# A change to a kernel

A Trainium2 kernel in Tile for eight cores. Each change is traced through the code before it is run; then its result is given, and at the end why.

## The inputs

From the reference program:

~~~python
kernel_name = 'mk_seq_postln_d1_jaxref_r8_fe6ef7'
_drawn_inputs = setup_float32
def setup_float32(seed: int=0):
    np.random.seed(seed)
    _w = jnp.asarray
    def _L0_attn_setup():
        import jax, jax.numpy as jnp
        import numpy as np
        D = 128
        H = 16
        DH = D // H
        key = jax.random.key(0)
        ks = jax.random.split(key, 7)
        s = 0.02
        return {'z': jax.random.normal(ks[0], (8, 128, D), dtype=jnp.float32), 'ln_w': jnp.ones((D,), dtype=jnp.float32), 'ln_b': jnp.zeros((D,), dtype=jnp.float32), 'W_qkv': jax.random.normal(ks[1], (D, 3 * D), dtype=jnp.float32) * s, 'b_qkv': jnp.zeros((3 * D,), dtype=jnp.float32), 'W_proj': jax.random.normal(ks[2], (D, D), dtype=jnp.float32) * s, 'b_proj': jnp.zeros((D,), dtype=jnp.float32)}
    _L0_attn_in = _L0_attn_setup()
    def _L0_ffn_setup():
        import jax, jax.numpy as jnp
        import numpy as np
        D = 128
        N_EXP = 8
        TOP_K = 1
        key = jax.random.key(0)
        ks = jax.random.split(key, 7)
        s = 0.02
        return {'x': jax.random.normal(ks[0], (4, 256, D), jnp.float32), 'gate_w': jax.random.normal(ks[1], (D, N_EXP), jnp.float32) * s, 'gate_b': jnp.zeros((N_EXP,), jnp.float32), 'w1': jax.random.normal(ks[2], (N_EXP, D, 4 * D), jnp.float32) * s, 'b1': jnp.zeros((N_EXP, 4 * D), jnp.float32), 'w2': jax.random.normal(ks[3], (N_EXP, 4 * D, D), jnp.float32) * s, 'b2': jnp.zeros((N_EXP, D), jnp.float32)}
    _L0_ffn_in = _L0_ffn_setup()
    _d = {'L0_attn_z': _L0_attn_in['z'], 'L0_attn_ln_w': _L0_attn_in['ln_w'], 'L0_attn_ln_b': _L0_attn_in['ln_b'], 'L0_attn_W_qkv': _L0_attn_in['W_qkv'], 'L0_attn_b_qkv': _L0_attn_in['b_qkv'], 'L0_attn_W_proj': _L0_attn_in['W_proj'], 'L0_attn_b_proj': _L0_attn_in['b_proj'], 'L0_ffn_gate_w': _L0_ffn_in['gate_w'], 'L0_ffn_gate_b': _L0_ffn_in['gate_b'], 'L0_ffn_w1': _L0_ffn_in['w1'], 'L0_ffn_b1': _L0_ffn_in['b1'], 'L0_ffn_w2': _L0_ffn_in['w2'], 'L0_ffn_b2': _L0_ffn_in['b2']}
    _x0 = _d['L0_attn_z']
    _d['L0_attn_z'] = jax.random.normal(jax.random.fold_in(jax.random.key(0), 1), (8, 512, 128), dtype=_x0.dtype)
    del _x0
    return _d
def setup_float32(seed=0):
    import zlib
    import numpy as np
    out = dict(_drawn_inputs(seed))
    spreads = {'L0_attn_ln_w': (1.0, 0.6),
     'L0_attn_ln_b': (0.0, 0.8),
     'L0_attn_b_qkv': (0.0, 0.665),
     'L0_attn_b_proj': (0.0, 0.1),
     'L0_ffn_gate_b': (0.0, 0.5),
     'L0_ffn_b1': (0.0, 0.8),
     'L0_ffn_b2': (0.0, 0.474)}
    factors = {'L0_attn_W_qkv': 8.0,
     'L0_attn_W_proj': 4.265,
     'L0_ffn_gate_w': 3.063,
     'L0_ffn_w1': 5.991,
     'L0_ffn_w2': 5.461}
    for name, (base, spread) in spreads.items():
        noise = np.random.default_rng([zlib.crc32(name.encode()), seed]).standard_normal(out[name].shape)
        drawn = base * np.exp(spread * noise) if base else spread * noise
        out[name] = jnp.asarray(drawn.astype(out[name].dtype))
    for name, factor in factors.items():
        out[name] = (out[name] * factor).astype(out[name].dtype)
    return out
def setup_inputs():
    return {k: jnp.asarray(v).astype(jnp.bfloat16) for k, v in setup_float32(0).items()}
~~~

## The kernel

This version passes the check below.

~~~python
import functools
import numpy as np
from concourse import bass
from concourse import mybir
from concourse.masks import make_identity
from concourse.libnrt import ArmIdentity
from concourse.kernels.custom_comms.operand import get_peer_info
dt = mybir.dt
AF = mybir.ActivationFunctionType
ALU = mybir.AluOpType
AX = mybir.AxisListType
ALPHA = 1.5
SUM_LO, SUM_HI = 1e-19, 1e19
SCALE = 8 ** -0.5
NWARM = 12
def input_shard_spec():
    return {"L0_attn_z": (("core_a", "core_b", "hbm"), None, None)}
def kernel(tc, ins, outs):
    nc = tc.nc
    f32, f32r, bf16 = dt.float32, dt.float32r, dt.bfloat16
    z = ins["L0_attn_z"]
    out = outs[0]
    with (
        tc.sbuf_pool(name="c", bufs=1) as cp,
        tc.sbuf_pool(name="w", bufs=2) as wp,
        tc.sbuf_pool(name="pp", bufs=7) as pp,
        tc.tile_pool(name="dr", bufs=1, space=bass.MemoryType.DRAM) as dp,
        tc.psum_pool(name="psA", bufs=1) as psA,
        tc.psum_pool(name="psM", bufs=1) as psM,
    ):
        P = {"a": [psA], "m": [psM]}
        turn = {"a": 0, "m": 0}
        opened = []
        def open_pool(name, bufs):
            pool = tc.psum_pool(name=name, bufs=bufs)
            opened.append(pool)
            return pool.__enter__()
        def single(k, name, shape, dtype):
            pool = P[k][turn[k] % len(P[k])]
            turn[k] += 1
            return pool.tile(list(shape), dtype, name=name, tag=k)
        def stile(name, shape=(128, 2, 512), dtype=f32):
            return P["s"].tile(list(shape), dtype, name=name, tag="s")
        def mtile(name, shape=(128, 512), dtype=f32):
            return single("m", name, shape, dtype)
        def atile(name):
            return single("a", name, (128, 512), f32)
        def regroup():
            opened.pop().__exit__(None, None, None)
            P["s"] = open_pool("psS2", 2)
            P["a"].append(open_pool("psA2", 1))
            P["m"].append(open_pool("psM2", 1))
            turn.update(a=1, m=1)
        P["s"] = open_pool("psS", 3)
        with tc.manual_schedule():
            body(tc, nc, ins, out, z, cp, wp, pp, dp, stile, mtile, atile, regroup)
        while opened:
            opened.pop().__exit__(None, None, None)
def body(tc, nc, ins, out, z, cp, wp, pp, dp, stile, mtile_, atile, regroup):
    alt = []
    def mtile(name, shape=(128, 512), dtype=dt.float32):
        return (alt[0] if alt else mtile_)(name, shape, dtype)
    f32, f32r, bf16 = dt.float32, dt.float32r, dt.bfloat16
    g_ = nc.gpsimd
    v_ = nc.vector
    a_ = nc.scalar
    pe = nc.tensor
    zt = cp.tile([128, 4, 128], bf16, name="zt")
    zr = z[0].rearrange("(p b) d -> p b d", b=4)
    nc.sync.dma_start(out=zt[:, 0:2], in_=zr[:, 0:2])
    a_.dma_start(out=zt[:, 2:4], in_=zr[:, 2:4])
    wqkv = cp.tile([128, 384], bf16, name="wqkv")
    a_.dma_start(out=wqkv[:], in_=ins["L0_attn_W_qkv"][:, :])
    a_.preload_act_table_set("natural_log_exp_and_others")
    lnc = cp.tile([128, 2], bf16, name="lnc")
    nc.sync.dma_start(out=lnc[:, 0:1], in_=ins["L0_attn_ln_w"][:].rearrange("(p o) -> p o", o=1))
    nc.sync.dma_start(out=lnc[:, 1:2], in_=ins["L0_attn_ln_b"][:].rearrange("(p o) -> p o", o=1))
    rows = cp.tile([1, 512], bf16, name="rows")
    nc.sync.dma_start(out=rows[:, 0:384], in_=ins["L0_attn_b_qkv"][:].rearrange("(o n) -> o n", o=1))
    mk = np.zeros((128, 16), np.float32)
    p = np.arange(128)
    r = p % 4
    mk[:, 0] = (r == 1)
    mk[:, 1] = np.where(r == 3, 0.0, -3.0e38)
    mk[:, 2] = (r != 3)
    mk[:, 3] = (r == 2)
    mk[:, 4] = (r == 3)
    mk[:, 5:13] = np.arange(8, 0, -1)
    mk[:, 13] = np.where(r == 3, -2.0, 1.0)
    mkd = nc.inline_tensor(mk, name="mk")
    mks = cp.tile([128, 16], f32, name="mks")
    nc.sync.dma_start(out=mks[:], in_=mkd[:, :])
    negw = mks[:, 5:13]
    nc.sync.dma_start(out=rows[:, 384:512], in_=ins["L0_attn_b_proj"][:].rearrange("(o n) -> o n", o=1))
    grow = cp.tile([1, 8], bf16, name="grow")
    nc.sync.dma_start(out=grow[:], in_=ins["L0_ffn_gate_b"][:].rearrange("(o n) -> o n", o=1))
    wpj = cp.tile([128, 128], bf16, name="wpj")
    nc.sync.dma_start(out=wpj[:], in_=ins["L0_attn_W_proj"][:, :])
    gw = cp.tile([128, 8], bf16, name="gw")
    nc.sync.dma_start(out=gw[:], in_=ins["L0_ffn_gate_w"][:, :])
    b1 = cp.tile([8, 512], bf16, name="b1")
    nc.sync.dma_start(out=b1[:], in_=ins["L0_ffn_b1"][:, :])
    b2 = cp.tile([8, 128], bf16, name="b2")
    nc.sync.dma_start(out=b2[:], in_=ins["L0_ffn_b2"][:, :])
    w1 = cp.tile([128, 8, 512], bf16, name="w1")
    nc.sync.dma_start(out=w1[:], in_=ins["L0_ffn_w1"][:, :, :].rearrange("e d f -> d e f"))
    w2 = cp.tile([128, 8, 4, 128], bf16, name="w2")
    nc.sync.dma_start(out=w2[:], in_=ins["L0_ffn_w2"][:, :, :].rearrange("e (c p) d -> p e c d", p=128))
    wu = cp.tile([128, 512], bf16, name="wu")
    v_.memset(wu[:], 0.0)
    eps_t = cp.tile([128, 1], f32, name="eps_t")
    v_.memset(eps_t[:], 1e-5)
    ones_b = cp.tile([1, 128], bf16, name="ones_b")
    v_.memset(ones_b[:], 1.0)
    ones_r = cp.tile([128, 2], f32r, name="ones_r")
    v_.memset(ones_r[:].bitcast(f32), 1.0)
    idf = cp.tile([128, 128], f32, name="idf")
    make_identity(nc, idf[:])
    wps = atile("wps")
    def warm(n):
        for _ in range(4 * n):
            pe.matmul(wps[:, 0:128], lhsT=wu[:, 0:128], rhs=wu[:, 0:128], start=True, stop=True)
    warm(NWARM)
    bq = cp.tile([1, 8, 8, 4], bf16, name="bq")
    wq = cp.tile([128, 8, 8, 4], bf16, name="wq")
    wk = cp.tile([128, 8, 8, 4], bf16, name="wk")
    def spread(eng, dst, src, P):
        eng.tensor_copy(
            dst[:], src.rearrange("p (h d) -> p h d", d=8).unsqueeze(3).broadcast_to([P, 8, 8, 4]))
    vpad = cp.tile([128, 8, 8, 136], f32r, name="vpad")
    def vpad_init(b, eng=g_):
        c = 64 if b % 2 == 0 else 0
        eng.memset(vpad[:, b].bitcast(f32), 0.0)
        eng.memset(vpad[:, b, :, c:c + 8].bitcast(f32), 1.0)
    vpad_init(0)
    vpad_init(1, v_)
    spread(g_, bq, rows[:, 0:64], 1)
    def rstd(rs, var, scale=1.0):
        lv = wp.tile(list(rs.shape), f32, name="lv")
        a_.activation(lv[:], var, AF.Ln, bias=eps_t[:, 0:1], scale=scale)
        a_.activation(rs, lv[:], AF.Exp, scale=-0.5)
    st = cp.tile([128, 4, 6], f32, name="st")
    mv = cp.tile([128, 4, 2], f32, name="mv")
    rs = cp.tile([128, 4], f32, name="rs")
    for b in range(4):
        v_.bn_stats(st[:, b, :], zt[:, b, :])
    for b in range(4):
        v_.bn_aggr(mv[:, b, :], st[:, b, :])
    rstd(rs[:], mv[:, :, 1])
    spread(v_, wk, wqkv[:, 128:192], 128)
    spread(v_, wq, wqkv[:, 0:64], 128)
    wsq = cp.tile([128, 3, 128], bf16, name="wsq")
    wk2 = wk[:].rearrange("p h d r -> p (h d r)")
    g_.tensor_tensor(wsq[:, 0:2].rearrange("p g c -> p (g c)"), wk2, wk2, op=ALU.mult)
    g_.tensor_tensor(wsq[:, 2], wqkv[:, 128:256], wqkv[:, 128:256], op=ALU.mult)
    for b in (2, 4, 6):
        vpad_init(b)
    lnf = cp.tile([128, 2], f32, name="lnf")
    v_.tensor_copy(lnf[:], lnc[:])
    lw2 = cp.tile([128, 1], bf16, name="lw2")
    v_.tensor_tensor(lw2[:], lnf[:, 0:1], lnf[:, 0:1], op=ALU.mult)
    nmr = cp.tile([128, 4], f32, name="nmr")
    v_.scalar_tensor_tensor(nmr[:], mv[:, :, 0], -1.0, rs[:], op0=ALU.mult, op1=ALU.mult)
    zh = cp.tile([128, 4, 128], f32, name="zh")
    znh = cp.tile([128, 512], bf16, name="znh")
    znl = cp.tile([128, 512], bf16, name="znl")
    H2 = [slice(0, 256), slice(256, 512)]
    zps = [mtile("zps0"), atile("zps1")]
    for b in range(4):
        if b % 2 == 0:
            v_.tensor_scalar(zh[:, b, :], zt[:, b, :], mv[:, b, 0:1], rs[:, b:b + 1],
                             op0=ALU.subtract, op1=ALU.mult)
        else:
            a_.activation(zh[:, b, :], zt[:, b, :], AF.Identity, bias=nmr[:, b:b + 1], scale=rs[:, b:b + 1])
    kq = cp.tile([128, 4, 2, 512], bf16, name="kq")
    ka, qa = kq[:, :, 0], kq[:, :, 1]
    bqs = cp.tile([128, 3], f32, name="bqs")
    ksd = cp.tile([128, 3], f32, name="ksd")
    kad = cp.tile([128, 2], f32, name="kad")
    def lw(w_, g):
        return w_[:].rearrange("p h d r -> p (h d r)")[:, 128 * g:128 * g + 128]
    def qk_one(w_, g, t):
        pe.matmul(t[:], lhsT=lw(w_, g), rhs=znh[:], start=True, stop=False)
        pe.matmul(t[:], lhsT=lw(w_, g), rhs=znl[:], start=False, stop=True)
        return t
    def qk_compact(cs, t):
        pe.matmul(t, lhsT=wqkv[:, cs], rhs=znh[:], start=True, stop=False)
        pe.matmul(t, lhsT=wqkv[:, cs], rhs=znl[:], start=False, stop=True)
    src = cp.tile([128, 6, 512], bf16, name="src")
    KLO, KHI, QHI, QLO, KRG, QRE = range(6)
    def compact_k(kt):
        g_.tensor_scalar(src[:, KRG], ksd[:, 2:3].broadcast_to([128, 512]), -2.0, None, op0=ALU.mult)
        v_.tensor_copy(src[:, KHI], kt[:])
        v_.tensor_tensor(src[:, KLO], kt[:], src[:, KHI], op=ALU.subtract)
    def compact_q(qt):
        v_.tensor_copy(src[:, QHI], qt[:])
        v_.tensor_tensor(src[:, QLO], qt[:], src[:, QHI], op=ALU.subtract)
        v_.tensor_scalar(src[:, QRE], qt[:], 0.0, None, op0=ALU.max)
        for g in (2, 3):
            for r, (a, b) in enumerate(((KHI, QHI), (KHI, QLO), (KLO, QHI), (KRG, QRE))):
                nc.sync.dma_start(out=kq[:].rearrange("(x r) g i q -> r x g i q", r=4)[r, :, g],
                                  in_=src[32 * g:32 * g + 32, a:b + 1:b - a, :])
    bps = stile("bps")[:, 0, :]
    for i in range(3):
        wq_, wb_ = (lw(wq, i), lw(bq, i)) if i < 2 else (wqkv[:, 0:128], rows[:, 0:128])
        pe.matmul(bps[:, i:i + 1], lhsT=wq_, rhs=lnc[:, 1:2], start=True, stop=False)
        pe.matmul(bps[:, i:i + 1], lhsT=wb_, rhs=ones_b[:, 0:1], start=False, stop=True)
        pe.matmul(bps[:, 4 + i:5 + i], lhsT=wsq[:, i, :], rhs=lw2[:], start=True, stop=True)
    lks = cp.tile([128, 3], f32, name="lks")
    a_.activation(lks[:], bps[:, 4:7], AF.Ln, bias=eps_t[:, 0:1], scale=ALPHA * ALPHA)
    a_.activation(ksd[:], lks[:], AF.Exp, scale=0.5)
    for b in range(4):
        pe.transpose(zps[b // 2][:, 128 * (b % 2):128 * (b % 2) + 128], zh[:, b, :], idf[:])
    v_.tensor_scalar(bqs[:], bps[:, 0:3], SCALE, None, op0=ALU.mult)
    v_.tensor_scalar(kad[:], ksd[:, 0:2], mks[:, 13:14], None, op0=ALU.mult)
    kq0 = [stile("kq0"), stile("kq1")]
    for h in range(2):
        t = H2[h]
        a_.activation(znh[:, t], zps[h][:, 0:256], AF.Copy, scale=lnf[:, 0:1])
        v_.scalar_tensor_tensor(znl[:, t], zps[h][:, 0:256], lnf[:, 0:1], znh[:, t], op0=ALU.mult, op1=ALU.subtract)
        for zz in (znh, znl):
            for i, w_ in enumerate((wk, wq)):
                pe.matmul(kq0[h][:, i, 0:256], lhsT=lw(w_, 0), rhs=zz[:, t], start=(zz is znh), stop=(zz is znl))
    kt = wp.tile([128, 512], f32, name="kt")
    qt = wp.tile([128, 512], f32, name="qt")
    kh = wp.tile([128, 512], bf16, name="kh")
    qh = wp.tile([128, 512], bf16, name="qh")
    def a_kt(h):
        a_.activation(kt[:, H2[h]], kq0[h][:, 0, 0:256], AF.Identity, bias=kad[:, 0:1], scale=mks[:, 2:3])
    def a_qt(h):
        a_.activation(qt[:, H2[h]], kq0[h][:, 1, 0:256], AF.Identity, bias=bqs[:, 0:1], scale=SCALE)
        a_.activation(qh[:, H2[h]], qt[:, H2[h]], AF.Copy, scale=mks[:, 0:1])
    def v_ka(h):
        t = H2[h]
        v_.tensor_scalar(kh[:, t], kt[:, t], mks[:, 3:4], None, op0=ALU.mult)
        v_.tensor_tensor(ka[:, 0, t], kt[:, t], kh[:, t], op=ALU.subtract)
    def v_qa(h):
        t = H2[h]
        v_.scalar_tensor_tensor(qa[:, 0, t], qt[:, t], mks[:, 1:2], qh[:, t], op0=ALU.max, op1=ALU.subtract)
    a_kt(0)
    a_qt(0)
    a_qt(1)
    a_kt(1)
    v_ka(0)
    v_qa(0)
    v_qa(1)
    v_ka(1)
    def qk_chain(g, kp, qp):
        kt = wp.tile([128, 512], f32, name="kt")
        qt = wp.tile([128, 512], f32, name="qt")
        kh = wp.tile([128, 512], bf16, name="kh")
        qh = wp.tile([128, 512], bf16, name="qh")
        v_.tensor_scalar(kt[:], kp, mks[:, 2:3], kad[:, g:g + 1], op0=ALU.mult, op1=ALU.add)
        v_.tensor_scalar(kh[:], kt[:], mks[:, 3:4], None, op0=ALU.mult)
        v_.tensor_tensor(ka[:, g, :], kt[:], kh[:], op=ALU.subtract)
        v_.tensor_scalar(qt[:], qp, SCALE, bqs[:, g:g + 1], op0=ALU.mult, op1=ALU.add)
        v_.tensor_scalar(qh[:], qt[:], mks[:, 0:1], None, op0=ALU.mult)
        v_.scalar_tensor_tensor(qa[:, g, :], qt[:], mks[:, 1:2], qh[:], op0=ALU.max, op1=ALU.subtract)
    vps = mtile("vps")
    for b in range(4):
        o = vps[:, 128 * b:128 * b + 128]
        pe.matmul(o, lhsT=znh[:, 128 * b:128 * b + 128], rhs=wqkv[:, 256:384], start=True, stop=False)
        pe.matmul(o, lhsT=znl[:, 128 * b:128 * b + 128], rhs=wqkv[:, 256:384], start=False, stop=True)
    def v_put(hf):
        v_.tensor_copy(
            vpad[:].rearrange("p (b f) h c -> p f b h c", f=2)[:, hf, :, :, 64 * hf:64 * hf + 8],
            vps[:].rearrange("p (b f h d) -> p f b h d", f=2, h=8, d=8)[:, hf])
    v_put(0)
    kqc = stile("kqc")
    qk_compact(slice(0, 128), kqc[:, 1, :])
    qk_compact(slice(128, 256), kqc[:, 0, :])
    kp1 = qk_one(wk, 1, atile("kp1"))
    ktc = wp.tile([128, 512], f32, name="kt")
    qtc = wp.tile([128, 512], f32, name="qt")
    a_.activation(qtc[:], kqc[:, 1, :], AF.Identity, bias=bqs[:, 2:3], scale=SCALE)
    a_.activation(ktc[:], kqc[:, 0, :], AF.Identity, bias=ksd[:, 2:3])
    for b in (3, 5, 7):
        vpad_init(b)
    wpf = cp.tile([128, 128], f32, name="wpf")
    wpc = cp.tile([128, 128], f32, name="wpc")
    bcs = cp.tile([128, 128], f32, name="bcs")
    gbs = cp.tile([128, 8], f32, name="gbs")
    gwf = cp.tile([128, 8], f32, name="gwf")
    base = cp.tile([128, 4, 128], f32, name="base")
    baseT = cp.tile([128, 512], f32, name="baseT")
    idb = cp.tile([128, 128], bf16, name="idb")
    wm = cp.tile([128, 2], f32, name="wm")
    vbc = cp.tile([128, 128], f32, name="vbc")
    for dst, srct in ((wpf, wpj), (gwf, gw), (idb, idf)):
        g_.tensor_copy(dst[:], srct[:])
    for b in range(4):
        g_.tensor_scalar(base[:, b, :], zt[:, b, :], mv[:, b, 0:1], 2.0, op0=ALU.subtract, op1=ALU.mult)
    def prep_a():
        bp = mtile("bp")
        pe.matmul(bp[:, 0:1], lhsT=wqkv[:, 256:384], rhs=lnc[:, 1:2], start=True, stop=False)
        pe.matmul(bp[:, 0:1], lhsT=rows[:, 256:384], rhs=ones_b[:, 0:1], start=False, stop=True)
        v_.tensor_copy(vbc[:], bp[:, 0:1].broadcast_to([128, 128]))
        v_.tensor_reduce(wm[:, 0:1], wpf[:], axis=AX.X, op=ALU.add)
        v_.tensor_scalar(wm[:, 0:1], wm[:, 0:1], 1.0 / 128, None, op0=ALU.mult)
        v_.tensor_scalar(wpc[:], wpf[:], wm[:, 0:1], None, op0=ALU.subtract)
    def prep_b():
        bp2 = mtile("bp2")
        pe.matmul(bp2[:, 0:128], lhsT=vbc[:], rhs=wpf[:], start=True, stop=False)
        pe.matmul(bp2[:, 0:128], lhsT=ones_b[:], rhs=rows[:, 384:512], start=False, stop=True)
        pe.matmul(bp2[:, 128:136], lhsT=ones_b[:], rhs=grow[:], start=True, stop=True)
        v_.tensor_copy(gbs[:], bp2[:, 128:136])
        v_.tensor_reduce(wm[:, 1:2], bp2[:, 0:128], axis=AX.X, op=ALU.add)
        v_.tensor_scalar(wm[:, 1:2], wm[:, 1:2], 1.0 / 128, None, op0=ALU.mult)
        v_.tensor_scalar(bcs[:], bp2[:, 0:128], wm[:, 1:2], None, op0=ALU.subtract)
        for b in range(4):
            g_.tensor_tensor(base[:, b, :], base[:, b, :], bcs[:], op=ALU.add)
    def prep_c():
        bt = mtile("bt")
        for b in range(4):
            pe.transpose(bt[:, 128 * b:128 * b + 128], base[:, b, :], idf[:])
        v_.tensor_copy(baseT[:], bt[:])
    ms = cp.tile([128, 512], f32, name="ms")
    rr = cp.tile([128, 512], f32, name="rr")
    def norm0(av0, h):
        t = H2[h]
        v_.reciprocal(rr[0:64, t], av0[64:128, t])
        v_.tensor_tensor(ms[0:64, t], av0[0:64, t], rr[0:64, t], op=ALU.mult)
    lr = cp.tile([64, 512], f32, name="lr")
    xT = cp.tile([128, 512], f32, name="xT")
    sq = cp.tile([128, 512], f32r, name="sq")
    rs2 = cp.tile([128, 4], f32, name="rs2")
    rb = cp.tile([128, 4], bf16, name="rb")
    lg = cp.tile([128, 4, 8], f32, name="lg")
    lm = cp.tile([128, 4], f32, name="lm")
    eq = cp.tile([128, 4, 8], f32, name="eq")
    em = cp.tile([128, 4], f32, name="em")
    sel = cp.tile([128, 4, 8], bf16, name="sel")
    ex = cp.tile([128, 4, 8], f32, name="ex")
    es = cp.tile([128, 4], f32, name="es")
    pb = cp.tile([128, 4], f32, name="pb")
    xn = cp.tile([128, 512], bf16, name="xn")
    selT = cp.tile([8, 512], bf16, name="selT")
    sm = cp.tile([128, 2, 8, 256], bf16, name="sm")
    xe = cp.tile([128, 2, 8, 256], bf16, name="xe")
    hh = cp.tile([128, 2, 4, 256], bf16, name="hh")
    hm = cp.tile([128, 2, 8, 4, 256], bf16, name="hm")
    x = cp.tile([128, 4, 128], f32, name="x")
    x2 = cp.tile([128, 4, 128], f32, name="x2")
    st3 = cp.tile([128, 4, 6], f32, name="st3")
    mv3 = cp.tile([128, 4, 2], f32, name="mv3")
    rs3 = cp.tile([128, 4], f32, name="rs3")
    mine = cp.tile([128, 4, 128], bf16, name="mine")
    nh = cp.tile([128, 4], f32, name="nh")
    md = dp.tile([8, 256], bf16, name="md")
    v_.memset(nh[:], -0.5)
    T = {}
    def n1(h, av1):
        t = H2[h]
        a_.activation(lr[:, t], av1[0:64, 0:256], AF.Ln)
        a_.activation(rr[64:128, t], lr[:, t], AF.Exp, scale=-1.0)
        v_.tensor_tensor(ms[64:128, t], av1[64:128, 0:256], rr[64:128, t], op=ALU.mult)
    def n2(h, make=mtile):
        t = H2[h]
        pT = make("pT")
        pe.matmul(pT[:, 0:256], lhsT=wpc[:], rhs=ms[:, t], start=True, stop=True)
        v_.tensor_tensor(xT[:, t], pT[:, 0:256], baseT[:, t], op=ALU.add)
    def n3(h, again=False, fill=(), mid=None):
        fill = list(fill)
        t = H2[h]
        v_.tensor_tensor(sq[:, t], xT[:, t], xT[:, t], op=ALU.mult)
        if mid:
            mid()
        def between():
            if fill:
                fill.pop(0)()
        gps = T["g", h] if again else mtile("gps")
        T["g", h] = gps
        for b in range(2):
            tb = slice(256 * h + 128 * b, 256 * h + 128 * b + 128)
            pe.matmul(gps[:, 16 * b:16 * b + 8], lhsT=xT[:, tb], rhs=gwf[:], start=True, stop=True)
            between()
        for b in range(2):
            tb = slice(256 * h + 128 * b, 256 * h + 128 * b + 128)
            pe.matmul(gps[:, 16 * b + 8:16 * b + 10], lhsT=sq[:, tb], rhs=ones_r[:], start=True, stop=True)
            between()
        while fill:
            between()
    def b8(ap):
        return ap.unsqueeze(2).broadcast_to([128, 2, 8])
    def n4a(h, on_act):
        bs = slice(2 * h, 2 * h + 2)
        gv = T["g", h][:, 0:32].rearrange("p (b e) -> p b e", e=16)
        if on_act:
            rstd(rs2[:, bs], gv[:, :, 8], scale=1.0 / 128)
        else:
            ve = wp.tile([128, 2], f32, name="ve")
            v_.tensor_scalar(ve[:], gv[:, :, 8], 1.0 / 128, 1e-5, op0=ALU.mult, op1=ALU.add)
            g_.tensor_tensor(rs2[:, bs], ve[:], nh[:, bs], op=ALU.pow)
    def n4b(h):
        bs = slice(2 * h, 2 * h + 2)
        gv = T["g", h][:, 0:32].rearrange("p (b e) -> p b e", e=16)
        for b in range(2 * h, 2 * h + 2):
            v_.scalar_tensor_tensor(lg[:, b], gv[:, b - 2 * h, 0:8], rs2[:, b:b + 1], gbs[:],
                                    op0=ALU.mult, op1=ALU.add)
        v_.tensor_copy(rb[:, bs], rs2[:, bs])
        v_.tensor_reduce(lm[:, bs], lg[:, bs], axis=AX.X, op=ALU.max)
        for b in range(2 * h, 2 * h + 2):
            v_.scalar_tensor_tensor(eq[:, b], lg[:, b], lm[:, b:b + 1], negw, op0=ALU.is_ge, op1=ALU.mult)
        v_.tensor_reduce(em[:, bs], eq[:, bs], axis=AX.X, op=ALU.max)
        v_.tensor_tensor(sel[:, bs], eq[:, bs], b8(em[:, bs]), op=ALU.is_equal)
        v_.tensor_tensor(ex[:, bs], lg[:, bs], b8(lm[:, bs]), op=ALU.subtract)
    def n5(h):
        t = H2[h]
        rbp = mtile("rbp")
        for b in range(2):
            pe.matmul(rbp[:, 128 * b:128 * b + 128],
                      lhsT=rb[:, 2 * h + b:2 * h + b + 1].broadcast_to([128, 128]), rhs=idb[:],
                      start=True, stop=True)
        v_.tensor_tensor(xn[:, t], rbp[:, 0:256], xT[:, t], op=ALU.mult)
    SB = {}
    def n6p(h, ep, tile=None):
        sb = mtile("sb")[:] if tile is None else tile
        SB[h, ep] = sb
        for e in range(2):
            for b in range(2):
                pe.matmul(sb[:, 256 * e + 128 * b:256 * e + 128 * b + 128],
                          lhsT=sel[:, 2 * h + b, 2 * ep + e:2 * ep + e + 1].broadcast_to([128, 128]), rhs=idb[:],
                          start=True, stop=True)
    def n6c(h, ep, on_act):
        sv = SB[h, ep].rearrange("p (e t) -> p e t", e=2)
        if on_act:
            a_.copy(sm[:, h, 2 * ep:2 * ep + 2, :], sv)
        else:
            v_.tensor_copy(sm[:, h, 2 * ep:2 * ep + 2, :], sv)
    def n6x(h, ep):
        es_ = slice(2 * ep, 2 * ep + 2)
        xb = xn[:, H2[h]].unsqueeze(1).broadcast_to([128, 2, 256])
        v_.tensor_tensor(xe[:, h, es_, :], sm[:, h, es_, :], xb, op=ALU.mult)
    def n6d(h, ep):
        xb = xn[:, H2[h]].unsqueeze(1).broadcast_to([128, 2, 256])
        v_.tensor_tensor(xe[:, h, 2 * ep:2 * ep + 2, :], SB[h, ep].rearrange("p (e t) -> p e t", e=2), xb, op=ALU.mult)
    def n7(h, on_act):
        stp = mtile("stp", (8, 256), bf16)
        for b in range(2):
            pe.transpose(stp[:, 128 * b:128 * b + 128], sel[:, 2 * h + b, :], idb[:])
        return functools.partial(a_.copy if on_act else v_.tensor_copy, selT[:, H2[h]], stp[:])
    def l1_mms(h, c2, es_):
        def mm(e, c):
            f = 128 * (2 * c2 + c)
            pe.matmul(T["h", h, c2][:, 256 * c:256 * c + 256], lhsT=w1[:, e, f:f + 128], rhs=xe[:, h, e, :],
                      start=(e == 0 and c == 0), stop=False)
        return [functools.partial(mm, e, c) for e in es_ for c in range(2)]
    def l1(h, c2, es_):
        for mm in l1_mms(h, c2, es_):
            mm()
    def l1_end(h, c2):
        for c in range(2):
            f = 128 * (2 * c2 + c)
            pe.matmul(T["h", h, c2][:, 256 * c:256 * c + 256], lhsT=b1[:, f:f + 128], rhs=selT[:, H2[h]],
                      start=False, stop=(c == 1))
        a_.activation(hh[:, h, 2 * c2:2 * c2 + 2, :].rearrange("p c t -> p (c t)"), T["h", h, c2][:], AF.Gelu)
    def xback(h):
        xps = mtile("xps")
        for b in range(2):
            k = 2 * h + b
            pe.transpose(xps[:, 128 * b:128 * b + 128], xT[:, 128 * k:128 * k + 128], idf[:])
        for b in range(2):
            k = 2 * h + b
            a_.activation(x[:, k, :], xps[:, 128 * b:128 * b + 128], AF.Copy, scale=rs2[:, k:k + 1])
    def prob_a(h):
        bs = slice(2 * h, 2 * h + 2)
        a_.activation(ex[:, bs], ex[:, bs], AF.Exp)
    def prob_b(h):
        bs = slice(2 * h, 2 * h + 2)
        v_.tensor_reduce(es[:, bs], ex[:, bs], axis=AX.X, op=ALU.add)
        v_.reciprocal(pb[:, bs], es[:, bs])
    def l2_start(h):
        if h == 0:
            yt = stile("yt")
            T["y", 0], T["y", 1] = yt[:, 0, :], yt[:, 1, :]
        else:
            T["y", 2], T["y", 3] = atile("yp")[:], stile("yt")[:, 0, :]
        for b in range(2):
            k = 2 * h + b
            yp = T["y", k]
            pe.matmul(yp[:, 0:128], lhsT=selT[:, 128 * k:128 * k + 128], rhs=b2[:], start=True, stop=False)
    PE_LAST = 7
    EORD = (0, 1, 2, 3, 5, 6, 4, 7)
    def l2_mask(h, c2, e):
        eng = g_ if e in (4, 7) else v_
        cs = slice(2 * c2, 2 * c2 + 2)
        eng.tensor_tensor(hm[:, h, e, cs, :], hh[:, h, cs, :],
                          sm[:, h, e, :].unsqueeze(1).broadcast_to([128, 2, 256]), op=ALU.mult)
    def l2_mm(h, c2, e, bs=(0, 1)):
        for c in (2 * c2, 2 * c2 + 1):
            for b in bs:
                pe.matmul(T["y", 2 * h + b][:, 0:128], lhsT=hm[:, h, e, c, 128 * b:128 * b + 128],
                          rhs=w2[:, e, c, :], start=False, stop=(c == 3 and e == PE_LAST))
    def fin(k, on_act):
        v_.scalar_tensor_tensor(x2[:, k, :], T["y", k][:, 0:128], pb[:, k:k + 1], x[:, k, :], op0=ALU.mult, op1=ALU.add)
        v_.bn_stats(st3[:, k, :], x2[:, k, :])
        v_.bn_aggr(mv3[:, k, :], st3[:, k, :])
        r3 = rs3[:, k:k + 1]
        if not on_act:
            v_.tensor_scalar(r3, mv3[:, k, 1:2], 1e-5, None, op0=ALU.add)
            g_.tensor_tensor(r3, r3, nh[:, 0:1], op=ALU.pow)
    def fin2(k):
        v_.tensor_scalar(mine[:, k, :], x2[:, k, :], mv3[:, k, 0:1], rs3[:, k:k + 1],
                         op0=ALU.subtract, op1=ALU.mult)
    tiles = []
    for g in range(2):
        for hp in range(2):
            for kb in range(4):
                tiles.append((None, g, hp, kb))
    for h in range(2):
        for g in (2, 3):
            for hp in range(2):
                for kp in range(2):
                    tiles.append((h, g, hp, kp))
    NT = len(tiles)
    S = {}
    av = {}
    def emit_s(t):
        h, g, hp, k = tiles[t]
        S[t] = stile("s")
        if h is None:
            todo = [(jj, slice(0, 512), k, slice(0, 512)) for jj in range(2)]
        else:
            todo = [(jj, slice(256 * i, 256 * i + 256), 2 * k + i, H2[h]) for i in range(2) for jj in range(2)]
        for jj, o, kb, qs in todo:
            j = 2 * hp + jj
            pe.matmul(S[t][:, jj, o], lhsT=ka[32 * j:32 * j + 32, g, 128 * kb:128 * kb + 128],
                      rhs=qa[32 * j:32 * j + 32, g, qs], start=True, stop=True, tile_position=(32 * j, 0))
    def av_mms(t, pt):
        h, g, hp, k = tiles[t]
        first = t in (0, 16, 24)
        last = t in (15, 23, 31)
        if first:
            av[h] = mtile_("av0") if h == 0 else atile(f"av{h}")
        hf = g // 2
        n = 512 if h is None else 256
        todo = [(jj, slice(0, 512), k) for jj in range(2)] if h is None else \
            [(jj, slice(256 * i, 256 * i + 256), 2 * k + i) for jj in range(2) for i in range(2)]
        def mm(i, jj, o, kb):
            h8 = (4 * g + 2 * hp + jj) % 8
            pe.matmul(av[h][:, 0:n],
                      lhsT=vpad[:, 2 * kb + hf].rearrange("p h c -> p (h c)")[:, 128 * h8:128 * h8 + 128],
                      rhs=pt[:, jj, o], start=(first and i == 0), stop=(last and i == len(todo) - 1))
        return [functools.partial(mm, i, *x_) for i, x_ in enumerate(todo)]
    def emit_av(t, pt):
        for mm in av_mms(t, pt):
            mm()
    hooks = {
        0: [lambda: qk_chain(1, kp1[:], qp1[:])],
        1: [lambda: compact_k(ktc), lambda: compact_q(qtc)],
        8: [prep_a],
        10: [prep_b],
        14: [prep_c],
        17: [lambda: norm0(av[None], 0)],
        19: [lambda: norm0(av[None], 1)],
        26: [lambda: n1(0, av[0]), lambda: n2(0)],
        28: [lambda: n4b(0), lambda: guard(0)],
        30: [lambda: n5(0)],
    }
    pre = {
        28: [lambda: n3(0), lambda: n4a(0, False)],
    }
    good = cp.tile([128, 2, 512], bf16, name="good")
    flg = cp.tile([128, 1], bf16, name="flg")
    flag = cp.tile([1, 1], dt.int32, name="flag")
    ones_c = cp.tile([128, 1], bf16, name="ones_c")
    v_.memset(ones_c[:], 1.0)
    def guard(h):
        t = H2[h]
        g_.tensor_scalar(good[:, 0, t], rr[:, t], SUM_LO, None, op0=ALU.is_ge)
        g_.tensor_scalar(good[:, 1, t], rr[:, t], SUM_HI, None, op0=ALU.is_le)
    def guard_p():
        cnt = T["cnt"] = stile("cnt")[:, 0, :]
        for b in range(4):
            for i in range(2):
                pe.matmul(cnt[:, 0:1], lhsT=good[:, i, 128 * b:128 * b + 128], rhs=ones_c[:],
                          start=(b + i == 0), stop=(b + i == 4))
    def flag_p():
        v_.tensor_scalar(flg[:], T["cnt"][:, 0:1], 1023.5, None, op0=ALU.is_ge)
    def guard_q():
        cnt = T["cnt"]
        pe.matmul(cnt[0:1, 8:9], lhsT=flg[:], rhs=ones_c[:], start=True, stop=True)
        v_.tensor_scalar(flag[:], cnt[0:1, 8:9], 127.5, None, op0=ALU.is_lt)
    def redo():
        hints = dict(hint_engines=())
        mxs = cp.tile([128, 16], f32, name="mxs")
        mxr = cp.tile([128, 16], f32, name="mxr")
        part = cp.tile([128, 4, 4, 8, 4], bf16, name="part")
        pt_ = pp.tile([128, 2, 512], f32r, name="pt")
        zc = wu
        vc = pp.tile([128, 2, 512], f32r, name="pt")[:].rearrange("p a b -> p (a b)")
        alt.append(stile)
        qc = wp.tile([128, 512], bf16, name="qh")
        kc = wp.tile([128, 512], bf16, name="kh")
        g_.memset(part[:], 0.0)
        with tc.For_i(0, 4, **hints) as g:
            gs = bass.ds(g, 1)
            qg = qa[:, gs, :].rearrange("p o q -> p (o q)")
            kg = ka[:, gs, :].rearrange("p o q -> p (o q)")
            v_.tensor_scalar(qc[:], qg, mks[:, 2:3], None, op0=ALU.mult)
            v_.tensor_copy(kc[:], kg)
            for qb in range(4):
                for hp in range(2):
                    st_ = stile("smax")
                    for jj in range(2):
                        r_ = slice(64 * hp + 32 * jj, 64 * hp + 32 * jj + 32)
                        pe.matmul(st_[:, jj, :],
                                  lhsT=qc[r_, 128 * qb:128 * qb + 128], rhs=kc[r_, :], start=True, stop=True,
                                  tile_position=(64 * hp + 32 * jj, 0))
                    v_.tensor_reduce(mxs[:, 4 * qb + 2 * hp:4 * qb + 2 * hp + 2], st_[:], axis=AX.X, op=ALU.max)
            v_.tensor_copy(mxr[:], mxs[:])
            mv_ = mxr[:].rearrange("p (b j) -> p b j", j=4)
            for i in range(3):
                v_.tensor_copy(part[:, :, :, i, 3], mv_)
                v_.tensor_tensor(mv_, mv_, part[:, :, :, i, 3], op=ALU.subtract)
            v_.tensor_scalar(kg, kc[:], mks[:, 2:3], mks[:, 4:5], op0=ALU.mult, op1=ALU.subtract)
            tp = mtile("tp", (128, 512), bf16)
            for qb in range(4):
                pe.transpose(tp[:, 128 * qb:128 * qb + 128],
                             part[:, qb].rearrange("p j d r -> p (j d r)"), idb[:])
            v_.tensor_tensor(qg, qc[:], tp[:], op=ALU.add)
        a_.preload_act_table_set("natural_log_exp_and_others")
        acc = mtile_("acc", (128, 512), f32)
        def half(hf, kb):
            v_.tensor_copy(kc[:, 0:256].rearrange("p (g k) -> p g k", g=2),
                           ka[:, 2 * hf:2 * hf + 2, bass.ds(kb * 128, 128)])
            v_.tensor_copy(vc, vpad[:].rearrange("p (k f) h c -> p k f (h c)", f=2)[
                :, bass.ds(kb, 1), hf, 0:1024].rearrange("p o c -> p (o c)"))
            for g in range(2):
                for hp in range(2):
                    st_ = stile("s2")
                    for jj in range(2):
                        r_ = slice(64 * hp + 32 * jj, 64 * hp + 32 * jj + 32)
                        pe.matmul(st_[:, jj, :], lhsT=kc[r_, 128 * g:128 * g + 128], rhs=qa[r_, 2 * hf + g, :],
                                  start=True, stop=True, tile_position=(64 * hp + 32 * jj, 0))
                    a_.activation(pt_[:], st_[:], AF.Exp)
                    for jj in range(2):
                        h8 = 4 * g + 2 * hp + jj
                        pe.matmul(acc[:], lhsT=vc[:, 128 * h8:128 * h8 + 128],
                                  rhs=pt_[:, jj, :], start=False, stop=False)
        for hf in range(2):
            pe.matmul(acc[:], lhsT=zc[:, 0:128], rhs=zc[:], start=True, stop=False)
            with tc.For_i(0, 4, **hints) as kb:
                half(hf, kb)
            pe.matmul(acc[:], lhsT=zc[:, 0:128], rhs=zc[:], start=False, stop=True)
            for h in range(2):
                if hf == 0:
                    norm0(acc, h)
                else:
                    n1(h, acc[:, H2[h]])
        for h in range(2):
            n2(h)
            n3(h, h == 1)
            n4a(h, False)
        n4b(0)
        n5(0)
        n7(0, False)()
        for ep in range(4):
            n6p(0, ep)
            n6c(0, ep, False)
            n6x(0, ep)
        prob_a(0)
        a_.preload_act_table(AF.Gelu)
        T["h", 0, 0] = stile("hpr")[:, 0, :]
        l1(0, 0, range(8))
        l1_end(0, 0)
        alt.clear()
    emit_s(0)
    emit_s(1)
    emit_s(2)
    v_put(1)
    qp1 = mtile("qp1")
    for _ in range(8):
        pe.matmul(qp1[:, 0:128], lhsT=wu[:, 0:128], rhs=wu[:, 0:128], start=True, stop=True)
    qk_one(wq, 1, qp1)
    PT = {}
    for t in range(NT):
        PT[t] = pp.tile([128, 2, 512], f32r, name="pt")
        a_.activation(PT[t][:], S[t][:], AF.Exp)
        if t % 2 == 0:
            if 2 < t + 2 < NT:
                emit_s(t + 2)
            if t != 2 and t + 3 < NT:
                emit_s(t + 3)
            for f in pre.get(t, ()):
                f()
            if t > 0:
                emit_av(t - 2, PT[t - 2])
                emit_av(t - 1, PT[t - 1])
            if t == 2:
                emit_s(t + 3)
        for f in hooks.get(t, ()):
            f()
    emit_av(NT - 2, PT[NT - 2])
    emit_av(NT - 1, PT[NT - 1])
    regroup()
    n6p(0, 0, stile("sbt")[:, 0, :])
    n6p(0, 1, atile("sb1")[:])
    n6p(0, 2)
    T["h", 0, 0] = stile("hp")[:, 0, :]
    T["h", 0, 1] = atile("hpa")[:]
    n6d(0, 0)
    n1(1, av[1])
    guard(1)
    n6c(0, 1, True)
    n6x(0, 1)
    n6p(0, 3)
    n6c(0, 2, True)
    n6x(0, 2)
    prob_a(0)
    n6c(0, 3, True)
    n6c(0, 0, True)
    l1(0, 0, (0, 1))
    n2(1, atile)
    n6x(0, 3)
    l1(0, 0, (2, 3, 4))
    guard_p()
    a_.preload_act_table(AF.Gelu)
    n3(1, False, [guard_q, n7(0, False)] + l1_mms(0, 0, (5, 6, 7)), flag_p)
    n4a(1, False)
    l1_end(0, 0)
    bad = nc.values_load(flag[0:1, 0:1], min_val=0, max_val=1)
    with tc.If(bad > 0):
        redo()
    n4b(1)
    l2_mask(0, 0, 4)
    l2_mask(0, 0, 7)
    l2_mask(0, 0, 0)
    l1(0, 1, range(6))
    n5(1)
    l2_mask(0, 0, 1)
    l1(0, 1, (6,))
    n7(1, False)()
    l1(0, 1, (7,))
    l1_end(0, 1)
    nc.sync.dma_start(out=md[:], in_=selT[:, 256:512])
    for ep in range(4):
        eng = nc.sync
        eng.dma_start(out=sm[:, 1, 2 * ep:2 * ep + 2, :],
                      in_=md[2 * ep:2 * ep + 2, :].unsqueeze(0).broadcast_to([128, 2, 256]))
    for e in (2, 3, 5, 6):
        l2_mask(0, 0, e)
    l2_start(0)
    for e in EORD:
        l2_mm(0, 0, e)
    for e in range(8):
        l2_mask(0, 1, e)
    for ep in range(4):
        n6x(1, ep)
    prob_b(0)
    for e in EORD:
        l2_mm(0, 1, e)
    xback(0)
    T["h", 1, 0] = stile("hp")[:, 0, :]
    T["h", 1, 1] = atile("hpa")[:]
    l1(1, 0, range(8))
    l1_end(1, 0)
    ev = [cp.tile([128, 8, 128 * n], bf16, name=f"ev{i}") for i, n in enumerate((2, 2))]
    with tc.collective(replica_groups=[list(range(8))], shared_outs=[t[:] for t in ev], sems=3) as cc:
        def send(i, h, lo, n):
            cc.remote_dma_broadcast_einops(ev[h][:, :, lo:lo + n],
                                           mine[:, 2 * h:2 * h + 2, :].rearrange("p b d -> p (b d)")[:, lo:lo + n],
                                           remote_sem=cc.sems[i], repeat="R p f -> S p R f")
        def store(h):
            orr = out.rearrange("r (p b) d -> p r (b d)", b=4)[:, :, 256 * h:256 * h + 256]
            for q, eng in enumerate((nc.sync, nc.scalar)):
                eng.dma_start(out=orr[:, 4 * q:4 * q + 4], in_=ev[h][:, 4 * q:4 * q + 4, :])
        for b in range(2):
            fin(b, False)
        for b in range(2):
            fin2(b)
        for e in range(8):
            l2_mask(1, 0, e)
        send(0, 0, 0, 256)
        l1(1, 1, range(8))
        l1_end(1, 1)
        a_.preload_act_table_set("natural_log_exp_and_others")
        prob_a(1)
        xback(1)
        for e in range(8):
            l2_mask(1, 1, e)
        prob_b(1)
        l2_start(1)
        for e in EORD:
            l2_mm(1, 0, e)
        for b in range(2):
            for e in EORD:
                l2_mm(1, 1, e, (b,))
        cc.wait_inc(cc.sems[0], 16, acquire=[ev[0][:]])
        store(0)
        for b in range(2):
            fin(2 + b, True)
        for b in range(2):
            rstd(rs3[:, 2 + b:3 + b], mv3[:, 2 + b, 1:2])
        for b in range(2):
            fin2(2 + b)
        core = {a.logical: a.pa for a in (ArmIdentity(k, n=128) for k in range(128))}
        for arm in tc.SwitchCoreId([mybir.EngineType.Pool, mybir.EngineType.SP], n=128):
            r = arm.logical % 8
            to = core[arm.logical - r]
            peer = get_peer_info(arm.pa, to)
            for b in range(2):
                lo = 128 * b
                cc.remote_dma(ev[1][:, r, lo:lo + 128], mine[:, 2 + b, :], remote_sem=cc.sems[1 + b],
                              pid=peer.peer_pid, routing_id=peer.peer_routing_id, dma_engine_mask=peer.peer_dma_mask)
            if r == 0:
                n = sum(bin(get_peer_info(core[arm.logical + q], to).peer_dma_mask).count("1")
                        for q in range(8))
                for b in range(2):
                    cc.wait_inc(cc.sems[1 + b], n, acquire=[ev[1][:, :, 128 * b:128 * b + 128]])
                orr = out.rearrange("r (p b) d -> p r (b d)", b=4)[:, :, 256:512]
                for q in range(2):
                    nc.sync.dma_start(out=orr[:, 4 * q:4 * q + 4], in_=ev[1][:, 4 * q:4 * q + 4, :])
~~~

## The check

Each version is built for the chip and then run in the instruction-level simulator with its race detector on. The run must end, and the outputs must be finite and agree with the reference within bounds. A version can fail by a data race, a semaphore race, a deadlock, NaN or inf, wrong values, a read of memory that it has not written, or a refusal by the build. The simulator fills memory that was never written with NaN and refuses most reads of bytes that still belong to an earlier tile. Tile gives a tile its slot at its first write; tiles of one tag take their slots in the order in which the code first writes them, while other ready work may be reordered; a deadlock over slots is found when the kernel is built. The race detector takes semaphore waits and drains, with what follows from them, as order. Queue order serves between TensorE's matmuls and transposes, except in the row-tile case below; on another engine it does not order a compute instruction's write after an earlier compute instruction's read, whatever the distance. It also counts as data races, when nothing orders them, two engines on one PSUM bank and 32-partition quadrant, reads included; two matmuls from different row tiles of one tiling mode into one bank and quadrant; and two Pool instructions in which different Q7 cores both read or both write the same 16 partitions, the cores being counted from each operand's start partition. A wait on an engine's compute instruction covers its earlier compute instructions. Most reads of SBUF or PSUM bytes last written under another tensor's name are refused, padding included.

## Change 1, to the kernel above

~~~diff
--- before.py
+++ after.py
@@ -12,7 +12,6 @@
 ALPHA = 1.5
 SUM_LO, SUM_HI = 1e-19, 1e19
 SCALE = 8 ** -0.5
-NWARM = 12
 def input_shard_spec():
     return {"L0_attn_z": (("core_a", "core_b", "hbm"), None, None)}
 def kernel(tc, ins, outs):
@@ -120,13 +119,10 @@
     def warm(n):
         for _ in range(4 * n):
             pe.matmul(wps[:, 0:128], lhsT=wu[:, 0:128], rhs=wu[:, 0:128], start=True, stop=True)
-    warm(NWARM)
-    bq = cp.tile([1, 8, 8, 4], bf16, name="bq")
-    wq = cp.tile([128, 8, 8, 4], bf16, name="wq")
-    wk = cp.tile([128, 8, 8, 4], bf16, name="wk")
-    def spread(eng, dst, src, P):
-        eng.tensor_copy(
-            dst[:], src.rearrange("p (h d) -> p h d", d=8).unsqueeze(3).broadcast_to([P, 8, 8, 4]))
+    warm(8)
+    def lw(src_, g):
+        return src_[:, 32 * g:32 * g + 32].unsqueeze(2).broadcast_to([src_.shape[0], 32, 4])
+    wq, wk = wqkv[:, 0:128], wqkv[:, 128:256]
     vpad = cp.tile([128, 8, 8, 136], f32r, name="vpad")
     def vpad_init(b, eng=g_):
         c = 64 if b % 2 == 0 else 0
@@ -134,7 +130,6 @@
         eng.memset(vpad[:, b, :, c:c + 8].bitcast(f32), 1.0)
     vpad_init(0)
     vpad_init(1, v_)
-    spread(g_, bq, rows[:, 0:64], 1)
     def rstd(rs, var, scale=1.0):
         lv = wp.tile(list(rs.shape), f32, name="lv")
         a_.activation(lv[:], var, AF.Ln, bias=eps_t[:, 0:1], scale=scale)
@@ -147,12 +142,8 @@
     for b in range(4):
         v_.bn_aggr(mv[:, b, :], st[:, b, :])
     rstd(rs[:], mv[:, :, 1])
-    spread(v_, wk, wqkv[:, 128:192], 128)
-    spread(v_, wq, wqkv[:, 0:64], 128)
-    wsq = cp.tile([128, 3, 128], bf16, name="wsq")
-    wk2 = wk[:].rearrange("p h d r -> p (h d r)")
-    g_.tensor_tensor(wsq[:, 0:2].rearrange("p g c -> p (g c)"), wk2, wk2, op=ALU.mult)
-    g_.tensor_tensor(wsq[:, 2], wqkv[:, 128:256], wqkv[:, 128:256], op=ALU.mult)
+    wsq = cp.tile([128, 128], bf16, name="wsq")
+    g_.tensor_tensor(wsq[:], wk, wk, op=ALU.mult)
     for b in (2, 4, 6):
         vpad_init(b)
     lnf = cp.tile([128, 2], f32, name="lnf")
@@ -177,8 +168,6 @@
     bqs = cp.tile([128, 3], f32, name="bqs")
     ksd = cp.tile([128, 3], f32, name="ksd")
     kad = cp.tile([128, 2], f32, name="kad")
-    def lw(w_, g):
-        return w_[:].rearrange("p h d r -> p (h d r)")[:, 128 * g:128 * g + 128]
     def qk_one(w_, g, t):
         pe.matmul(t[:], lhsT=lw(w_, g), rhs=znh[:], start=True, stop=False)
         pe.matmul(t[:], lhsT=lw(w_, g), rhs=znl[:], start=False, stop=True)
@@ -202,10 +191,11 @@
                                   in_=src[32 * g:32 * g + 32, a:b + 1:b - a, :])
     bps = stile("bps")[:, 0, :]
     for i in range(3):
-        wq_, wb_ = (lw(wq, i), lw(bq, i)) if i < 2 else (wqkv[:, 0:128], rows[:, 0:128])
+        wq_, wb_, ws_ = [lw(a, i) if i < 2 else a[:, 0:128] for a in (wq, rows[:, 0:128], wsq[:])]
         pe.matmul(bps[:, i:i + 1], lhsT=wq_, rhs=lnc[:, 1:2], start=True, stop=False)
         pe.matmul(bps[:, i:i + 1], lhsT=wb_, rhs=ones_b[:, 0:1], start=False, stop=True)
-        pe.matmul(bps[:, 4 + i:5 + i], lhsT=wsq[:, i, :], rhs=lw2[:], start=True, stop=True)
+        pe.matmul(bps[:, 4 + i:5 + i], lhsT=ws_, rhs=lw2[:], start=True, stop=True)
+    warm(4)
     lks = cp.tile([128, 3], f32, name="lks")
     a_.activation(lks[:], bps[:, 4:7], AF.Ln, bias=eps_t[:, 0:1], scale=ALPHA * ALPHA)
     a_.activation(ksd[:], lks[:], AF.Exp, scale=0.5)
@@ -229,10 +219,14 @@
         a_.activation(kt[:, H2[h]], kq0[h][:, 0, 0:256], AF.Identity, bias=kad[:, 0:1], scale=mks[:, 2:3])
     def a_qt(h):
         a_.activation(qt[:, H2[h]], kq0[h][:, 1, 0:256], AF.Identity, bias=bqs[:, 0:1], scale=SCALE)
-        a_.activation(qh[:, H2[h]], qt[:, H2[h]], AF.Copy, scale=mks[:, 0:1])
+    def v_kh(h):
+        t = H2[h]
+        v_.tensor_scalar(kh[:, t], kt[:, t], mks[:, 3:4], None, op0=ALU.mult)
+    def v_qh(h):
+        t = H2[h]
+        v_.tensor_scalar(qh[:, t], qt[:, t], mks[:, 0:1], None, op0=ALU.mult)
     def v_ka(h):
         t = H2[h]
-        v_.tensor_scalar(kh[:, t], kt[:, t], mks[:, 3:4], None, op0=ALU.mult)
         v_.tensor_tensor(ka[:, 0, t], kt[:, t], kh[:, t], op=ALU.subtract)
     def v_qa(h):
         t = H2[h]
@@ -241,18 +235,23 @@
     a_qt(0)
     a_qt(1)
     a_kt(1)
+    v_kh(0)
+    v_qh(0)
     v_ka(0)
+    v_qh(1)
     v_qa(0)
     v_qa(1)
+    v_kh(1)
     v_ka(1)
-    def qk_chain(g, kp, qp):
+    def k_chain(g, kp):
         kt = wp.tile([128, 512], f32, name="kt")
-        qt = wp.tile([128, 512], f32, name="qt")
         kh = wp.tile([128, 512], bf16, name="kh")
-        qh = wp.tile([128, 512], bf16, name="qh")
         v_.tensor_scalar(kt[:], kp, mks[:, 2:3], kad[:, g:g + 1], op0=ALU.mult, op1=ALU.add)
         v_.tensor_scalar(kh[:], kt[:], mks[:, 3:4], None, op0=ALU.mult)
         v_.tensor_tensor(ka[:, g, :], kt[:], kh[:], op=ALU.subtract)
+    def q_chain(g, qp):
+        qt = wp.tile([128, 512], f32, name="qt")
+        qh = wp.tile([128, 512], bf16, name="qh")
         v_.tensor_scalar(qt[:], qp, SCALE, bqs[:, g:g + 1], op0=ALU.mult, op1=ALU.add)
         v_.tensor_scalar(qh[:], qt[:], mks[:, 0:1], None, op0=ALU.mult)
         v_.scalar_tensor_tensor(qa[:, g, :], qt[:], mks[:, 1:2], qh[:], op0=ALU.max, op1=ALU.subtract)
@@ -546,8 +545,9 @@
         for mm in av_mms(t, pt):
             mm()
     hooks = {
-        0: [lambda: qk_chain(1, kp1[:], qp1[:])],
-        1: [lambda: compact_k(ktc), lambda: compact_q(qtc)],
+        0: [lambda: k_chain(1, kp1[:]), lambda: v_put(1)],
+        2: [lambda: q_chain(1, qk_one(wq, 1, mtile("qp1"))[:]),
+            lambda: compact_k(ktc), lambda: compact_q(qtc)],
         8: [prep_a],
         10: [prep_b],
         14: [prep_c],
@@ -668,11 +668,6 @@
     emit_s(0)
     emit_s(1)
     emit_s(2)
-    v_put(1)
-    qp1 = mtile("qp1")
-    for _ in range(8):
-        pe.matmul(qp1[:, 0:128], lhsT=wu[:, 0:128], rhs=wu[:, 0:128], start=True, stop=True)
-    qk_one(wq, 1, qp1)
     PT = {}
     for t in range(NT):
         PT[t] = pp.tile([128, 2, 512], f32r, name="pt")
@@ -684,11 +679,14 @@
                 emit_s(t + 3)
             for f in pre.get(t, ()):
                 f()
+            if t > 2:
+                emit_av(t - 2, PT[t - 2])
             if t > 0:
-                emit_av(t - 2, PT[t - 2])
                 emit_av(t - 1, PT[t - 1])
             if t == 2:
                 emit_s(t + 3)
+        if t == 1:
+            emit_av(0, PT[0])
         for f in hooks.get(t, ()):
             f()
     emit_av(NT - 2, PT[NT - 2])
~~~

### Trace

1. The hunks, in the diff's order.
- `NWARM` goes. `warm(8)` now runs early and `warm(4)` runs after the `bps` loop. Both write `wps`, PSUM tag "a".
- `bq`, `wq`, `wk` and `spread` go. `lw` becomes a broadcast view, and `wq`/`wk` become column slices of `wqkv`.
- `wsq` shrinks from [128,3,128] to [128,128], with one Pool multiply.
- The `bps` loop takes `wq_`, `wb_` and `ws_` through `lw` or as plain slices.
- `qh` of group 0 moves from ScalarE to VectorE, and `v_kh`/`v_qh` become separate calls.
- `qk_chain` splits into `k_chain` and `q_chain`.
- Hook 0 becomes `k_chain` and `v_put(1)`. Hook 2 becomes `qp1`, `q_chain` and the two compacts. Hook 1 goes.
- The `qp1` block before the loop goes, with its 8 filler matmuls.
- `emit_av(0)` runs at t=1, and t=2 emits only `emit_av(1)`.

2. Names. `NWARM`, `spread`, `bq`, `wk2` and the outer `qp1` have no remaining use in the printed code. `redo` uses `qa`, `ka`, `vpad`, `mks`, `wu` and `idb`, all untouched. `lw` is now defined before its first call in the `bps` loop. `wq` and `wk` are access patterns, and `rows[:, 0:128]` and `wsq[:]` are too, so `src_.shape[0]` gives 128, 1 and 128.

3. Values of the broadcast. The old expansion copied 64 source columns to (8,8,4), so expanded column 128g+4n+r held source column 32g+n. The new `src_[:, 32*g:32*g+32].unsqueeze(2).broadcast_to([.., 32, 4])` gives position 4n+r the source column 32g+n. For g=0 this is columns 0..31, and for g=1 columns 32..63. `wk` starts at column 128 of `wqkv`, as the old `wqkv[:, 128:192]` did. The bias rows use `rows[:, 0:128]`, whose first 64 columns are the old `rows[:, 0:64]`. The values are equal.

4. Legality of that operand. The stationary operand is now dim 0 of 128 (or 1) partitions, then [1,32] and [0,4]. The partition comes from dim 0 alone, which the Trainium skill's SBUF page requires, and later dims are element steps. A zero step in a stationary operand already occurs in `rb[...].broadcast_to([128, 128])`. New here is a second free dimension with 32·4 = 128 columns, matching 128 output partitions. The SBUF page describes an operand as a start address with step/count pairs in a 4-D layout, so the encoding has room. Whether the builder flattens 32×4 for the `lhsT` shape test is not printed; this is the one residual question. Nothing printed forbids it.

5. `wsq`. Old slots 0 and 1 were squares of the expanded `wk`; slot 2 was the square of `wqkv[:, 128:256]`. The new `wsq` is slot 2 only. For i=0,1 `lw(wsq[:], i)` replicates squared columns 32i..32i+31 four times, equal to squaring the replicated ones. For i=2 `a[:, 0:128]` is the whole. The Pool write precedes the `bps` matmuls in the code and covers all 128 columns, so nothing unwritten is read. All operands start at partition 0.

6. `warm(4)` and tag "a". `zps1 = atile(...)` is called before `warm(4)`; psA has one slot. Does `zps1` claim the bank while `wps` still needs it? A slot is taken at first write. `zps1` is first written by `pe.transpose(zps[b // 2]...` for b=2, after `warm(4)` in the code. So `wps` keeps the bank through its last 16 matmuls, and only then does `zps1` get it. Both writers are TensorE, and the full 128-row matmuls and transposes are one row tile. The next "a" tile, `kp1`, follows the reads of `zps1` in the h=1 loop trip. No cycle.

7. Group 0 on VectorE. ScalarE writes `kt`/`qt` halves in the order kt0, qt0, qt1, kt1. VectorE then does kh0, qh0, ka0, qh1, qa0, qa1, kh1, ka1. Each `qh` half precedes its `v_qa`, and each `kh` half precedes its `v_ka`. `mks[:, 0:1]` is a [128,1] fp32 scalar, and multiplication by 0 or 1 then bf16 rounding gives what the ScalarE copy gave. Cross-engine waits on `qt` are Tile's. VectorE-to-VectorE read-after-write is also tracked by Tile.

8. Work-pool slots, bufs=2. Tag "kt": first `kt`, `ktc`, then the `k_chain` tile, which takes the first tile's slot after `v_ka(1)`. `ktc` keeps its slot until `compact_k` in hook 2; no fourth "kt" comes. Tag "qt": `qt`, `qtc`, then the `q_chain` tile, which needs `qt` freed by `v_qa(1)`. `qtc` waits for `compact_q`, after `q_chain`, but `q_chain` does not need its slot. Tags "kh"/"qh": two tiles each before `redo`. No block.

9. Tag "m", one slot: `zps0`, `vps`, `qp1`, `bp`. `v_put(1)` reads `vps` in hook 0. `qp1` is first written in hook 2, later in the code, so the release of `vps` stands before it. `v_put(1)` waits for `vps` and for Pool's `vpad_init(3,5,7)`, neither behind `qp1` on TensorE. `q_chain` reads `qp1` in hook 2, and `bp` comes in hook 8. `qk_one` returns `t`, so `[:]` is valid, and its first matmul has `start=True` over all 512 columns; removed fillers were not needed to set data.

10. Early `emit_av(0)`. At t=1 `atile("avNone")` wants the bank of `kp1`. The only reader of `kp1` is the first line of `k_chain`, emitted in hook 0, one trip earlier. That line needs `kad`, made long before. Then TensorE waits for exp of tile 0 and reads `vpad` block 0, filled by `v_put(0)`.

11. Counting the av stream: t=1 emits 0; t=2 skips `t > 2` and emits 1; t=4 emits 2, 3; t=16 emits 14, 15; t=30 emits 28, 29; the tail emits 30, 31. Each once, with `start` on tile 0 first and `stop` on 15. `norm0` at hook 17 still follows 15. Tile 16 is the first to read odd `vpad` blocks, and `v_put(1)` ran in hook 0.

12. Score slots, three double banks. s0..s2 fill them; at t=0 `emit_s(3)` waits for exp 0. At t=2 `emit_s(4)` waits for exp 1, then av(1), then `emit_s(5)` waits for exp 2, already emitted. TensorE's `qk_one` follows these. Exp 3 needs only s3. No cycle.

13. Late producers. Group 1 `ka`/`qa` are first read by tile 8, emitted at t=6; hooks 0 and 2 write them. Group 2 is first read by tile 16, emitted at t=14, after the eight DMAs of hook 2, and group 3 by tile 20, emitted at t=18. The move from hook 1 to hook 2 leaves ample code order, and Tile waits on the DMAs.

14. Weighing. No race, slot cycle, missing write or value change was found. The riskiest new access is the two-dimensional zero-step stationary operand, closed by 32·4 = 128 matching the output partitions and by the step/count operand form. The second riskiest, `warm(4)` after the `zps1` call, is closed by the slot being given at first write. The forecast is a pass, with a small remainder for a builder shape check on `lhsT`.

Verdict before the run: it passes the check (chance of passing: 86 in 100).

### Result

The version was refused by the build.

~~~text
AssertionError: matmul: the stationary operand (lhsT) lowers to [[384, 128], [1, 32], [0, 4]], which must be a [K, M] pattern with exactly one free dimension (got 3 dims including the partition dim); slice or rearrange lhsT so its free dims merge (the compiler back end: "RHS AP can only have one free dimension")
~~~

## Trying a fix

The build refuses a matmul whose `lhsT` lowers to [[384, 128], [1, 32], [0, 4]]: 128 partitions of the 384-column `wqkv`, then two free dims, where the rule allows exactly one. The change's `lw` brings this about: `unsqueeze(2).broadcast_to([..., 32, 4])` puts a step 0 of count 4 behind a step 1 of count 32, and these cannot merge. Step 4 left this check open. A `bps` matmul with `wq_` is the first such use in the code; `wb_` and `ws_` for i < 2, the `kq0` matmuls and both `qk_one` calls carry the same slip. `rb`'s broadcast has one free dim and is legal. A repair can store the fourfold columns contiguously for all four sources: q and k weights, q bias row and squared k weights. Rearranging the view cannot merge those dims. Filling tiles once before `bps` covers every `lw` use.

~~~diff
--- before.py
+++ after.py
@@ -121,7 +121,13 @@
             pe.matmul(wps[:, 0:128], lhsT=wu[:, 0:128], rhs=wu[:, 0:128], start=True, stop=True)
     warm(8)
-    def lw(src_, g):
-        return src_[:, 32 * g:32 * g + 32].unsqueeze(2).broadcast_to([src_.shape[0], 32, 4])
-    wq, wk = wqkv[:, 0:128], wqkv[:, 128:256]
+    bq = cp.tile([1, 8, 8, 4], bf16, name="bq")
+    wq = cp.tile([128, 8, 8, 4], bf16, name="wq")
+    wk = cp.tile([128, 8, 8, 4], bf16, name="wk")
+    wsx = cp.tile([128, 8, 8, 4], bf16, name="wsx")
+    def spread(eng, dst, src, P):
+        eng.tensor_copy(
+            dst[:], src.rearrange("p (h d) -> p h d", d=8).unsqueeze(3).broadcast_to([P, 8, 8, 4]))
+    def lw(w_, g):
+        return w_[:].rearrange("p h d r -> p (h d r)")[:, 128 * g:128 * g + 128]
     vpad = cp.tile([128, 8, 8, 136], f32r, name="vpad")
     def vpad_init(b, eng=g_):
@@ -131,4 +137,5 @@
     vpad_init(0)
     vpad_init(1, v_)
+    spread(g_, bq, rows[:, 0:64], 1)
     def rstd(rs, var, scale=1.0):
         lv = wp.tile(list(rs.shape), f32, name="lv")
@@ -143,6 +150,9 @@
         v_.bn_aggr(mv[:, b, :], st[:, b, :])
     rstd(rs[:], mv[:, :, 1])
+    spread(v_, wk, wqkv[:, 128:192], 128)
+    spread(v_, wq, wqkv[:, 0:64], 128)
     wsq = cp.tile([128, 128], bf16, name="wsq")
-    g_.tensor_tensor(wsq[:], wk, wk, op=ALU.mult)
+    g_.tensor_tensor(wsq[:], wqkv[:, 128:256], wqkv[:, 128:256], op=ALU.mult)
+    spread(g_, wsx, wsq[:, 0:64], 128)
     for b in (2, 4, 6):
         vpad_init(b)
@@ -192,5 +202,5 @@
     bps = stile("bps")[:, 0, :]
     for i in range(3):
-        wq_, wb_, ws_ = [lw(a, i) if i < 2 else a[:, 0:128] for a in (wq, rows[:, 0:128], wsq[:])]
+        wq_, wb_, ws_ = (lw(wq, i), lw(bq, i), lw(wsx, i)) if i < 2 else (wqkv[:, 0:128], rows[:, 0:128], wsq[:])
         pe.matmul(bps[:, i:i + 1], lhsT=wq_, rhs=lnc[:, 1:2], start=True, stop=False)
         pe.matmul(bps[:, i:i + 1], lhsT=wb_, rhs=ones_b[:, 0:1], start=False, stop=True)
~~~

Every `lw` result is now a slice of 128 contiguous columns with one free dim, the form that the passing kernel used. Values are unchanged: column 128g+4n+r holds source column 32g+n. `wsx` (512 bytes per partition) and `wsq` (256) take the former 768. All fills precede `bps` and start at partition 0. What remains is a fault that the refusal hid: `warm(4)` after the `zps1` call, the early `emit_av(0)` or the moved hooks. None shows a slot cycle or an unordered access. Chance of passing: 88 in 100.

The patched version passed the check.

The run confirms that contiguous expanded tiles satisfy the builder and that nothing behind the refusal fails this check; the patched version was not run on a chip. The patch cures the fault. It gives up reading the weights through views: three `spread` fills return and a fourth fills `wsx`. The single Pool multiply, the split chains and the moved hooks stay, though no run tested any of them alone.

## Why change 1 failed

The deciding rule, exactly one free dimension for a stationary operand, comes from the build's message. Before the change `spread` stored the fourfold repeats, and `lw` merged the tile with `rearrange("p h d r -> p (h d r)")` before slicing 128 contiguous columns. Zero steps beside another free dim stood in inputs of elementwise instructions, such as the source inside `spread`, which the build accepts, but in no stationary operand.

On a chip. The build refuses this version, so no program exists and nothing reaches a chip.

The trace in hindsight. Step 4 went wrong. It wrote the free dims correctly, then let the operand through because its 32·4 = 128 columns were "matching 128 output partitions" and because "The SBUF page describes an operand as a start address with step/count pairs in a 4-D layout". That is the general encoding of an operand; room in it does not settle how many free dims the build allows a stationary operand. The step even named a possible builder shape test, and step 14 reduced it to a small remainder. Step 14 also called the access "closed" on the same two grounds, neither of which answers that test.

The precedent that step 4 cited, `rb[...].broadcast_to([128, 128])`, says nothing about two free dims. Closer printed cases are flattened first: the old `lw`, and `vpad` with `"p h c -> p (h c)"`. Two dims with counts above 1 merge only when the outer step equals the inner step times the inner count; here that is 1 against 0·4, which could be worked out on paper. The patched version passed with steps 6 to 13 still describing its warm-up, chains and hooks, so what decided the run was the operand form in step 4.

To carry over. For any view used as a matmul's stationary operand outside DoubleRow, such as a broadcast that replaces a stored expansion, write its free dims as step and count and check that they merge into one; a matching column count is not enough.
